# A change to a kernel

A Trainium2 kernel in Tile for eight cores. Each change is traced through the code before it is run; then its result is given, and at the end why.

## The inputs

From the reference program:

~~~python
kernel_name = 'mk_adj_preln_d2_adj_r2_2d1a14'
~~~

The reference program's inputs, by name, type and shape, before any split over the cores:

~~~text
x: bfloat16 [2048, 512]
adj: bfloat16 [2048, 2048]
L0_gnn_W_seq: bfloat16 [512, 512]
L0_gnn_a1: bfloat16 [32]
L0_gnn_a2: bfloat16 [32]
L0_gnn_W_out: bfloat16 [512, 512]
L0_gnn_b_out: bfloat16 [512]
L1_gnn_W: bfloat16 [8, 512, 64]
L1_gnn_a1: bfloat16 [8, 64]
L1_gnn_a2: bfloat16 [8, 64]
L1_gnn_W1: bfloat16 [256, 512]
L1_gnn_b1: bfloat16 [256]
L1_gnn_W2: bfloat16 [128, 256]
L1_gnn_b2: bfloat16 [128]
L1_gnn_W3: bfloat16 [256, 128]
L1_gnn_b3: bfloat16 [256]
L1_gnn_W4: bfloat16 [512, 256]
L1_gnn_b4: bfloat16 [512]
~~~

## The kernel

This version passes the check below. Parts that the changes do not touch are left out, as marked.

~~~python
from contextlib import ExitStack
import concourse.bass as bass
from concourse import mybir
from concourse.replica_groups import get_cc_xor_peer_info
BF = mybir.dt.bfloat16
F16 = mybir.dt.float16
F32 = mybir.dt.float32
U32 = mybir.dt.uint32
AL = mybir.AluOpType
AF = mybir.ActivationFunctionType
AX = mybir.AxisListType
N = 2048
D = 512
NC = 8
CL = 50.0
ALPHA = 0.2
ET = 5
EC = ET * 128
ZC = 80
NS0, NS1 = 32, 8
C0, C1 = NS0 * 8, NS1 * 8
CC = C0 + C1
def input_shard_spec():
    return {}
def kernel(tc, ins, outs):
    nc = tc.nc
    out = outs[0]
    pid = nc.sync.partition_id()
    with ExitStack() as st:
        cp = st.enter_context(tc.tile_pool(name="const", bufs=1))
        wk = st.enter_context(tc.tile_pool(name="work", bufs=2))
        pp = st.enter_context(tc.tile_pool(name="ptile", bufs=3))
        dp = st.enter_context(tc.tile_pool(name="dram", bufs=1, space=bass.MemoryType.DRAM))
        ps = st.enter_context(tc.tile_pool(name="ps", bufs=2, space=bass.MemoryType.PSUM))
        pb = st.enter_context(tc.tile_pool(name="pb", bufs=6, space=bass.MemoryType.PSUM))
        ET_ = mybir.EngineType
        st.enter_context(tc.manual_schedule(engines={ET_.SP, ET_.DVE, ET_.Activation, ET_.PE, ET_.Pool}))
        def big(shape, name, dt=F32):
            return pb.tile(shape, dt, tag="big", name=name)
        def sml(shape, name, dt=F32):
            return ps.tile(shape, dt, tag="ps", name=name)
        wseq = cp.tile([128, 4, D], BF, name="wseq")
        nc.scalar.dma_start(wseq[:], ins["L0_gnn_W_seq"][:, :].rearrange("(k p) d -> p k d", p=128))
        xs = cp.tile([128, 2, D], BF, name="xs")
        xv = ins["x"][:, :].rearrange("(t p c) d -> c p t d", t=2, c=NC)[bass.ds(pid, 1)].squeeze(0)
        nc.sync.dma_start(xs[:], xv)
        ar0 = cp.tile([128, 2, 32], BF, name="ar0")
        nc.scalar.dma_start(ar0[:, 0], ins["L0_gnn_a1"][:].partition_broadcast(128))
        nc.scalar.dma_start(ar0[:, 1], ins["L0_gnn_a2"][:].partition_broadcast(128))
        anat = cp.tile([128, 2, N], BF, name="anat")
        av = ins["adj"][:, :].rearrange("(t p c) j -> c p t j", t=2, c=NC)[bass.ds(pid, 1)].squeeze(0)
        for t in range(2):
            nc.sync.dma_start(anat[:, t], av[:, t])
        ac1 = cp.tile([128, 4, 2], BF, name="ac1")
        w1l = cp.tile([128, 4, 8, 64], BF, name="w1l")
        wout = cp.tile([128, 4, D], BF, name="wout")
        W1n = cp.tile([128, 2, 512], BF, name="W1n")
        W2n = cp.tile([128, 1, 256], BF, name="W2n")
        W3n = cp.tile([128, 2, 128], BF, name="W3n")
        W4n = cp.tile([128, 4, 256], BF, name="W4n")
        bor = cp.tile([1, 512], BF, name="bor")
        b4b = cp.tile([128, 512], BF, name="b4b")
        bcb = cp.tile([128, 5], BF, name="bcb")
        def late_loads():
            nc.gpsimd.memset(w1l[0:1, 0, 0, 0:1], 0.0)
            for k in range(4):
                nc.sync.dma_start(w1l[:, k], ins["L1_gnn_W"][:, k * 128:(k + 1) * 128, :].rearrange("h p d -> p h d"))
            with nc.allow_non_contiguous_dma(reason="column layout"):
                for s, nm in enumerate(("L1_gnn_a1", "L1_gnn_a2")):
                    nc.sync.dma_start(ac1[:, :, s], ins[nm][:, :].flatten().rearrange("(k p) -> p k", p=128))
                for nm, o, n in (("L1_gnn_b1", 0, 2), ("L1_gnn_b2", 2, 1), ("L1_gnn_b3", 3, 2)):
                    nc.sync.dma_start(bcb[:, o:o + n], ins[nm][:].rearrange("(k p) -> p k", p=128))
        def later_loads():
            nc.sync.dma_start(wout[:], ins["L0_gnn_W_out"][:, :].rearrange("(k p) d -> p k d", p=128))
            nc.sync.dma_start(bor[:], ins["L0_gnn_b_out"][:].unsqueeze(0))
            nc.sync.dma_start(W1n[:], ins["L1_gnn_W1"][:, :].rearrange("(t p) k -> p t k", p=128))
            nc.sync.dma_start(W2n[:, 0], ins["L1_gnn_W2"][:, :])
            nc.sync.dma_start(W3n[:], ins["L1_gnn_W3"][:, :].rearrange("(t p) k -> p t k", p=128))
            nc.sync.dma_start(W4n[:], ins["L1_gnn_W4"][:, :].rearrange("(t p) k -> p t k", p=128))
            nc.sync.dma_start(b4b[:], ins["L1_gnn_b4"][:].partition_broadcast(128))
        def iota(dst, pattern, base=0, cm=0):
            nc.gpsimd.iota(dst, pattern=pattern, base=base, channel_multiplier=cm, allow_small_or_imprecise_dtypes=True)
        def blkdiag(H, name):
            dh = D // H
            m = wk.tile([128, 4, H], BF, tag="bm" + name, name=name, bufs=1)
            nc.gpsimd.memset(m[:], 1.0)
            nc.gpsimd.affine_select(out=m[:], in_=m[:], compare_op=AL.is_ge, fill=0.0, base=0, pattern=[[128, 4], [-dh, H]], channel_multiplier=1)
            nc.gpsimd.affine_select(out=m[:], in_=m[:], compare_op=AL.is_ge, fill=0.0, base=dh - 1, pattern=[[-128, 4], [dh, H]], channel_multiplier=-1)
            return m
        def warm(n):
            dps = sml([128, 512], "dps")
            for _ in range(n):
                nc.tensor.matmul(dps[:], lhsT=dum[:, 0:128], rhs=dum[:], start=True, stop=True)
        def tr4(src, name="pt", pool=None):
            pt = (pool or sml)([128, 4, 128], name, BF)
            for k in range(4):
                nc.tensor.transpose(pt[:, k], src[:, k * 128:(k + 1) * 128], ident[:])
            return pt
        def copy(eng, dst, src):
            if eng is nc.scalar:
                eng.copy(dst, src)
            else:
                eng.tensor_copy(dst, src)
        def fold_t(W, k, eng, pool=None):
            pt = tr4(W[:, k], pool=pool)
            wt = wk.tile([128, 4, 128], BF, tag="wt", name="wt", bufs=4)
            copy(eng, wt[:], pt[:])
            return wt
        def fold_m(pw, wt, bl, k):
            for o in range(4):
                nc.tensor.matmul(pw[:, k], lhsT=wt[:, o], rhs=bl[:, o].rearrange("p s h -> p (s h)"), start=(o == 0), stop=(o == 3))
        def fold_out(pw, H, name):
            wa = cp.tile([128, 4, 2, 2 * H], BF, name=name)
            nc.scalar.copy(wa[:, :, 0], pw[:])
            nc.vector.tensor_tensor(wa[:, :, 1], pw[:], wa[:, :, 0], AL.subtract)
            return wa
        def rstd(var, name):
            rs = cp.tile([128, 1], F32, name=name)
            ve = wk.tile([128, 1], F32, tag="ve", name="ve")
            nc.gpsimd.tensor_scalar(ve[:], var, 1e-5, None, AL.add)
            nc.gpsimd.tensor_tensor(rs[:], ve[:], mhalf[:], AL.pow)
            return rs
        def stats(src):
            bst = wk.tile([128, 6], F32, tag="bst", name="bst")
            nc.vector.bn_stats(bst[:], src)
            mv = wk.tile([128, 2], F32, tag="bmv", name="bmv")
            nc.vector.bn_aggr(mv[:], bst[:])
            return mv
        def proj(hT, W, wa, t, H):
            sl = slice(t * 128, (t + 1) * 128)
            psc = sml([128, 2 * H], "psc")
            for k in range(4):
                for s in range(2):
                    nc.tensor.matmul(psc[:], lhsT=hT[:, k, sl], rhs=wa[:, k, s], start=(k == 0 and s == 0), stop=(k == 3 and s == 1))
            pv = big([128, D], "pv")
            for k in range(4):
                nc.tensor.matmul(pv[:], lhsT=hT[:, k, sl], rhs=W[:, k], start=(k == 0), stop=(k == 3))
            return psc, pv
        def payload(pay, rr, pr, rs, t, H):
            psc, pv = pr
            dh = D // H
            HW = H * (dh + 1)
            sc = wk.tile([128, 32], F32, tag="sc", name="sc")
            nc.vector.tensor_scalar(sc[:, 0:2 * H], psc[:], rs[:], None, AL.mult)
            cl = wk.tile([128, 32], F32, tag="cl", name="cl")
            nc.vector.tensor_scalar(cl[:, 0:2 * H], sc[:, 0:2 * H], CL, -CL, AL.min, AL.max)
            vf = pay[:, HW - H:HW]
            nc.scalar.activation(vf, cl[:, H:2 * H], AF.Exp, scale=ALPHA)
            nc.scalar.activation(pay[:, HW:HW + 2 * H].rearrange("p (h u) -> p h u", u=2), cl[:, H:2 * H].unsqueeze(2).to_broadcast([128, H, 2]), AF.Exp, scale=1 - ALPHA)
            nc.scalar.activation(rr[:, t], cl[:, 0:H], AF.Exp, scale=-(1 - ALPHA))
            nc.vector.scalar_tensor_tensor(pay[:, 0:D].rearrange("p (d h) -> p h d", h=H), pv[:].rearrange("p (h d) -> p h d", h=H), rs[:], vf.unsqueeze(2).to_broadcast([128, H, dh]), AL.mult, AL.mult)
        def coll(outs_, n):
            return tc.collective(replica_groups=[list(range(NC))], shared_outs=outs_, sems=n)
        def send(cc, i, dst, src):
            cc.remote_dma_broadcast_einops(dst, src, remote_sem=cc.sems[i], repeat="R p f -> S R p f" if dst.shape[0] == NC else "R p f -> S p R f")
        PW0 = 33 * 16 + 32
        PW1 = 65 * 8 + 16
        ident = cp.tile([128, 128], BF, name="ident")
        nc.gpsimd.memset(ident[:], 0.0)
        nc.gpsimd.affine_select(out=ident[:], in_=ident[:], compare_op=AL.not_equal, fill=1.0, base=0, pattern=[[-1, 128]], channel_multiplier=1)
        m0 = blkdiag(16, "m0")
        dum = cp.tile([128, 512], BF, name="dum")
        nc.vector.memset(dum[:], 0.0)
        ones = cp.tile([128, 256], BF, name="ones")
        nc.vector.memset(ones[:], 1.0)
        mhalf = cp.tile([128, 1], F32, name="mhalf")
        nc.vector.memset(mhalf[:], -0.5)
        wrm = cp.tile([1, 1], F32, name="wrm")
        nc.scalar.activation(wrm[:], ones[0:1, 0:1], AF.Exp)
        warm(8)
        dmask = wk.tile([128, 32], BF, tag="dmask", name="dmask", bufs=1)
        with nc.allow_low_precision("sum of a one-hot row"):
            nc.vector.tensor_reduce(dmask[:], ident[:].rearrange("p (q d) -> p d q", q=4), AX.X, AL.add)
        am = wk.tile([128, 2, 32], BF, tag="am", name="am", bufs=1)
        nc.vector.tensor_tensor(am[:], ar0[:], dmask[:].unsqueeze(1).to_broadcast([128, 2, 32]), AL.mult)
        ac0 = cp.tile([128, 2], F32, name="ac0")
        nc.vector.tensor_reduce(ac0[:], am[:], AX.X, AL.add)
        bl0 = cp.tile([128, 4, 2, 16], BF, name="bl0")
        for s in range(2):
            nc.vector.tensor_scalar(bl0[:, :, s], m0[:], ac0[:, s:s + 1], None, AL.mult)
        tri = cp.tile([128, 128], F32, name="tri")
        nc.gpsimd.memset(tri[:], 1.0)
        nc.gpsimd.affine_select(out=tri[:], in_=tri[:], compare_op=AL.is_gt, fill=0.0, base=0, pattern=[[1, 128]], channel_multiplier=-1)
        iotam = cp.tile([128, 128], BF, name="iotam")
        iota(iotam[:].rearrange("p (a b) -> p a b", a=2), [[0, 2], [1, 64]])
        iotax = cp.tile([128, 128], BF, name="iotax")
        iota(iotax[:].rearrange("p (a b) -> p a b", a=8), [[0, 8], [1, 16]], base=64)
        ev0 = [cp.tile([128, NC, PW0], BF, name=f"ev0{t}") for t in range(2)]
        cctx = coll([e[:] for e in ev0], 2)
        cc = cctx.__enter__()
        hT0 = cp.tile([128, 4, 256], BF, name="hT0")
        wts = [fold_t(wseq, k, nc.vector if k == 0 else nc.scalar, big) for k in range(4)]
        rs0, hrs = [], []
        for t in range(2):
            mv = stats(xs[:, t])
            hr = wk.tile([128, D], BF, tag="hr", name="hr")
            nc.vector.tensor_scalar(hr[:], xs[:, t], mv[:, 0:1], 0.0, AL.subtract, AL.max)
            rs0.append(rstd(mv[:, 1:2], f"rs0{t}"))
            warm(1)
            pth = tr4(hr)
# ... lines 201 to 207 left out
        wa0 = cp.tile([128, 4, 2, 32], BF, name="wa0")
        nc.scalar.copy(wa0[:, :, 0], pw[:])
        nc.vector.tensor_tensor(wa0[:, :, 1], pw[:], wa0[:, :, 0], AL.subtract)
        nc.scalar.copy(hT0[:, :, 128:256], pth[:])
        warm(1)
        keyrow = cp.tile([128, N], F16, name="keyrow")
        iota(keyrow[:].rearrange("p (m c) -> p m c", c=NC), [[1, 256], [256, NC]], base=1)
        r0 = cp.tile([128, 2, 16], BF, name="r0")
        tab0 = dp.tile([N, PW0], BF, name="tab0")
        prj = [proj(hT0, wseq, wa0, t, 16) for t in range(2)]
        for t in range(2):
            pay = cp.tile([128, PW0], BF, name=f"pay0{t}")
            payload(pay, r0, prj[t], rs0[t], t, 16)
            send(cc, t, ev0[t][:], pay[:])
        for t in range(2):
            cc.wait_inc(cc.sems[t], 16, acquire=[ev0[t][:]])
        cctx.__exit__(None, None, None)
        late_loads()
        for t in range(2):
            nc.sync.dma_start(tab0[:].rearrange("(r t p) w -> t p r w", t=2, p=128)[t], ev0[t][:])
        later_loads()
        m8 = cp.tile([128, 8], F32, name="m8")
        nc.gpsimd.memset(m8[:], 1.0)
        nc.gpsimd.affine_select(out=m8[:], in_=m8[:], compare_op=AL.is_ge, fill=0.0, base=0, pattern=[[-16, 8]], channel_multiplier=1)
        nc.gpsimd.affine_select(out=m8[:], in_=m8[:], compare_op=AL.is_ge, fill=0.0, base=15, pattern=[[16, 8]], channel_multiplier=-1)
        iotae = cp.tile([128, EC], F16, name="iotae")
        iota(iotae[:], [[1, EC]])
        iotap1 = cp.tile([128, ET], F32, name="iotap1")
        iota(iotap1[:], [[128, ET]], base=1, cm=1)
        zer = cp.tile([128, CC], F16, name="zer")
        nc.gpsimd.memset(zer[:], 0.0)
        xm1 = cp.tile([128, 2, D], F32, name="xm1")
        for t in range(2):
            nc.gpsimd.tensor_scalar(xm1[:, t], xs[:, t], -1.0, None, AL.add)
        Obf = cp.tile([128, 33, 16], BF, name="Obf")
        nc.gpsimd.memset(Obf[:], 0.0)
        Obx = cp.tile([128, 33, 16], BF, name="Obx")
        bcf = cp.tile([128, 5], F32, name="bcf")
        nc.gpsimd.tensor_copy(bcf[:], bcb[:])
        m1 = blkdiag(8, "m1")
        bl1 = cp.tile([128, 4, 2, 8], BF, name="bl1")
        for s in range(2):
            nc.gpsimd.tensor_tensor(bl1[:, :, s], m1[:], ac1[:, :, s:s + 1].to_broadcast([128, 4, 8]), AL.mult)
        deg = cp.tile([128, 2], F32, name="deg")
        for t in range(2):
            dj = wk.tile([128, N], BF, tag="dj", name="dj", bufs=1)
            nc.scalar.activation(dj[:], anat[:, t], AF.Copy, accum_out=deg[:, t:t + 1])
        cand = cp.tile([128, CC], F16, name="cand")
        key0 = cp.tile([128, N], F16, name="key0")
        nc.vector.tensor_tensor(key0[:], anat[:, 0], keyrow[:], AL.mult)
        for s in range(NS0):
            nc.vector.max(cand[:, s * 8:(s + 1) * 8], key0[:].rearrange("p (k s) -> p s k", s=NS0)[:, s])
        z = cp.tile([128, 2], F32, name="z")
        nc.vector.tensor_scalar(z[:], deg[:], 0.0, None, AL.is_equal)
        zn = cp.tile([128, 1], F32, name="zn")
        nc.vector.tensor_tensor(zn[:], z[:, 0:1], z[:, 1:2], AL.add)
        pzo = sml([128, 1], "pzo")
        nc.tensor.matmul(pzo[:], lhsT=tri[:], rhs=zn[:], start=True, stop=True)
        key1 = cp.tile([128, N], F16, name="key1")
        nc.vector.tensor_tensor(key1[:], anat[:, 1], keyrow[:], AL.mult)
        zoff = cp.tile([128, 2], F32, name="zoff")
        nc.vector.tensor_copy(zoff[:, 0:1], pzo[:])
        nc.vector.tensor_tensor(zoff[:, 1:2], pzo[:], z[:, 0:1], AL.add)
        Zm = cp.tile([128, 2, 128], BF, name="Zm")
        Zx = cp.tile([128, 2, 128], BF, name="Zx")
        for t in range(2):
            nc.vector.tensor_scalar(Zm[:, t], iotam[:], zoff[:, t:t + 1], z[:, t:t + 1], AL.is_equal, AL.mult)
            nc.vector.tensor_scalar(Zx[:, t], iotax[:], zoff[:, t:t + 1], z[:, t:t + 1], AL.is_equal, AL.mult)
        rzb = cp.tile([128, 16 * ZC], BF, name="rzb")
# ... lines 277 to 285 left out
        ZT = cp.tile([128, 2, 2, 128], BF, name="ZT")
# ... lines 287 to 291 left out
        zd = cp.tile([128, 2, 2], BF, name="zd")
        nc.vector.tensor_copy(zd[:], z[:].unsqueeze(2).to_broadcast([128, 2, 2]))
        zT2 = cp.tile([2, 2, 128], BF, name="zT2")
# ... lines 295 to 303 left out
        def chunk_p(jc):
            t, c = jc // 8, jc % 8
            ev = ev0[t]
            P = pp.tile([128, 16 * ZC], BF, tag="P", name="P")
            pd = ev[:, c, 528:560].rearrange("p (h u) -> p h u", u=2).unsqueeze(2)
            for lo, n in ((0, 64), (1024, 16)):
                sl = slice(lo, lo + 16 * n)
                nc.vector.tensor_tensor(P[:, sl].rearrange("p (h y u) -> p h y u", h=16, u=2), rzb[:, sl].rearrange("p (h y u) -> p h y u", h=16, u=2), pd.to_broadcast([128, 16, n // 2, 2]), AL.max)
            Ps[jc] = P
        def chunk_m(jc):
            t, c = jc // 8, jc % 8
            P = Ps[jc]
            vv = ev0[t][:, c, 0:528].rearrange("p (d h) -> p h d", h=16)
            for b in range(8):
                nc.tensor.matmul(Om[b // 4][:, b % 4], lhsT=P[:, 128 * b:128 * b + 128], rhs=vv[:, 2 * b:2 * b + 2], start=(jc == 0 and b % 4 == 0), stop=(jc == 15), skip_group_check=True)
            for b in range(2):
                nc.tensor.matmul(Ox[b][:], lhsT=P[:, 1024 + 128 * b:1152 + 128 * b], rhs=vv[:, 8 * b:8 * b + 8], start=(jc == 0), stop=(jc == 15))
        def chunk(jc):
            chunk_p(jc)
            chunk_m(jc)
        nz = cp.tile([128, CC], F16, name="nz")
        nc.vector.tensor_scalar(nz[:], cand[:], 0.0, None, AL.is_gt)
        cs = cp.tile([128, CC], F16, name="cs")
        nc.vector.tensor_tensor_scan(cs[:], nz[:], zer[:], 0.0, AL.add, AL.add)
        cnt = cp.tile([128, 1], F32, name="cnt")
# ... lines 329 to 331 left out
        csnz = cp.tile([128, CC], F16, name="csnz")
        nc.vector.tensor_tensor(csnz[:], cs[:], nz[:], AL.mult)
        chunk(0)
        off = cp.tile([128, 2], F32, name="off")
        nc.vector.tensor_copy(off[:, 0:1], poff[:])
        nc.vector.tensor_tensor(off[:, 1:2], poff[:], cnt[:], AL.add)
        ra = wk.tile([128, EC], F16, tag="ra", name="ra", bufs=1)
        nc.vector.tensor_scalar(ra[:], iotae[:], off[:, 0:1], None, AL.is_ge)
        offc = cp.tile([128, 2], F16, name="offc")
        nc.vector.tensor_copy(offc[:, 0:1], off[:, 0:1])
        nc.vector.tensor_copy(offc[:, 1:2], cs[:, C0 - 1:C0])
        REh = cp.tile([128, EC], F16, name="REh")
        nc.vector.scalar_tensor_tensor(REh[:], iotae[:], off[:, 1:2], ra[:], AL.is_lt, AL.mult)
        RE = cp.tile([128, EC], BF, name="RE")
        nc.gpsimd.tensor_copy(RE[:], REh[:])
        ids = cp.tile([128, ET], F32, name="ids")
        S = cp.tile([128, ET, 2, 128], BF, name="S")
        te = cp.tile([128, 2, ET], F32, name="te")
        idx = cp.tile([128, ET], U32, name="idx")
        rank = cp.tile([128, ET], F32, name="rank")
# ... lines 352 to 355 left out
        def gmat(k):
            Rk = REh[:, k * 128:(k + 1) * 128]
            pool = sml if k % 2 else big
            g1 = pool([128, CC], "g1")
            nc.tensor.matmul(g1[:], lhsT=Rk, rhs=csnz[:], start=True, stop=True)
            g2 = pool([128, CC], "g2")
            nc.tensor.matmul(g2[:], lhsT=Rk, rhs=cand[:], start=True, stop=True)
            g2s = wk.tile([128, CC], F32, tag="g2s", name="g2s")
            nc.scalar.copy(g2s[:], g2[:])
            gs[k] = g1, g2s
        def gid(k):
            g1, g2s = gs[k]
            junk = wk.tile([128, CC], F32, tag="junk", name="junk", bufs=1)
            nc.vector.scalar_tensor_tensor(junk[:], g1[:], rank[:, k:k + 1], g2s[:], AL.is_equal, AL.mult, accum_out=ids[:, k:k + 1])
# ... lines 370 to 387 left out
        def edge_r(rr, H, name):
            pr = sml([128, ET, 2 * H], "pre")
            for k in range(ET):
                nc.tensor.matmul(pr[:, k], lhsT=RE[:, k * 128:(k + 1) * 128], rhs=rr[:].rearrange("p t h -> p (t h)"), start=True, stop=True)
            re2 = wk.tile([128, 2, ET, 16], F32, tag="re2", name="re2", bufs=1)
            for t in range(2):
                nc.vector.tensor_tensor(re2[:, t, :, 0:H], pr[:, :, t * H:(t + 1) * H], te[:, t].unsqueeze(2).to_broadcast([128, ET, H]), AL.mult)
            re = cp.tile([128, ET, H], BF, name=name)
            nc.vector.tensor_tensor(re[:], re2[:, 0, :, 0:H], re2[:, 1, :, 0:H], AL.add)
            return re
        def gather(table, PW):
            gts = []
            for k in range(ET):
                gt = wk.tile([128, PW0], BF, tag="gt", name="gt", bufs=ET)
                nc.gpsimd.indirect_dma_start(out=gt[:, 0:PW], out_offset=None, in_=table, in_offset=bass.IndirectOffsetOnAxis(ap=idx[:, k:k + 1], axis=0))
                gts.append(gt)
            return gts
        def edges(gts, re, H, num, first=False, mid=None):
            dh = D // H
            HW = H * (dh + 1)
            for k in range(ET):
                if mid is not None and k == ET - 1:
                    mid()
                gt = gts[k]
                w = wk.tile([128, 16], BF, tag="w", name="w", bufs=3)
                nc.vector.tensor_tensor(w[:, 0:H], re[:, k], gt[:, HW:HW + 2 * H:2], AL.max)
                wv = wk.tile([128, 528], BF, tag="wv", name="wv", bufs=4)
                nc.vector.tensor_tensor(wv[:, 0:HW].rearrange("p (d h) -> p d h", h=H), gt[:, 0:HW].rearrange("p (d h) -> p d h", h=H), w[:, 0:H].unsqueeze(1).to_broadcast([128, dh + 1, H]), AL.mult)
                for t in range(2):
                    nc.tensor.matmul(num[t][0][:, 0:272], lhsT=S[:, k, t], rhs=wv[:, 0:272], start=(first and k == 0), stop=(k == ET - 1))
                    nc.tensor.matmul(num[t][1][:, 0:HW - 272], lhsT=S[:, k, t], rhs=wv[:, 272:HW], start=(first and k == 0), stop=(k == ET - 1))
        def normalise(num, H, dst):
            dh = D // H
            d0 = 272 // H
            nB = H * (dh + 1) - 272
            rc = wk.tile([128, 16], F32, tag="rc", name="rc")
            nc.vector.tensor_scalar(rc[:, 0:H], num[1][:, nB - H:nB], 1e-30, None, AL.max)
            rd = wk.tile([128, 16], F32, tag="rd", name="rd")
            nc.vector.reciprocal(rd[:, 0:H], rc[:, 0:H])
            dv = dst[:].rearrange("p (h d) -> p d h", h=H)
            for u, (lo, n) in enumerate(((0, d0), (d0, dh - d0))):
                nc.vector.tensor_tensor(dv[:, lo:lo + n], num[u][:, 0:n * H].rearrange("p (d h) -> p d h", h=H), rd[:, 0:H].unsqueeze(1).to_broadcast([128, n, H]), AL.mult)
        gts0 = gather(tab0[:], PW0)
        oall = [cp.tile([128, NC - 1, D], BF, name=f"oall{t}") for t in range(2)]
        for t in range(2):
            nc.gpsimd.memset(oall[t][:], 0.0)
        tab1 = dp.tile([N, PW1], BF, name="tab1")
        tv1 = tab1[:].rearrange("(r t p) w -> t r p w", t=2, p=128)
        mall = cp.tile([128, NC, 8], BF, name="mall")
        cctx = coll([tv1[0], tv1[1], mall[:]], 3)
        cc = cctx.__enter__()
        chunk(5)
        re0 = edge_r(r0, 16, "re0")
        chunk(6)
        def wT(src, nt, nk, name):
            dst = cp.tile([128, nk, nt * 128], BF, name=name)
            for t in range(nt):
                pt = sml([128, nk, 128], "pt", BF)
                for k in range(nk):
                    nc.tensor.transpose(pt[:, k], src[:, t, k * 128:(k + 1) * 128], ident[:])
                nc.scalar.copy(dst[:, :, t * 128:(t + 1) * 128], pt[:])
            return dst
        for k in range(ET):
            pt = sml([128, 128], "pt2", BF)
            nc.tensor.transpose(pt[:], RE[:, k * 128:(k + 1) * 128], ident[:])
            for t in range(2):
                nc.scalar.mul(S[:, k, t], pt[:], te[:, t, k:k + 1])
            chunk(7 + k)
        w1f = w1l[:].rearrange("p k h d -> p k (h d)")
        wts = []
        wts.append(fold_t(w1f, 0, nc.scalar))
        wts.append(fold_t(w1f, 1, nc.scalar))
        chunk(12)
        wts.append(fold_t(w1f, 2, nc.scalar))
        wts.append(fold_t(w1f, 3, nc.scalar))
        chunk(13)
        pw = sml([128, 4, 16], "pw")
        for k in range(4):
            fold_m(pw, wts[k], bl1, k)
# ... lines 467 to 471 left out
        for u in range(2):
            for hh in range(2):
                pp_ = slice(hh * 64, hh * 64 + 64)
                nc.scalar.copy(Obv[pp_, :, 4 * u:4 * u + 4, hh].rearrange("p d b -> p b d"), Om[u][pp_, :, hh * 33:(hh + 1) * 33])
        for u in range(2):
            nc.vector.tensor_tensor(Obx[:, :, 8 * u:8 * u + 8].rearrange("p d h -> p h d"), Ox[u][:], m8[:].unsqueeze(2).to_broadcast([128, 8, 33]), AL.mult)
        num0 = [[big([128, 272], "num") for _ in range(2)] for _ in range(2)]
        for t in range(2):
            for u, (lo, hi) in enumerate(((0, 272), (272, 528))):
                nc.tensor.matmul(num0[t][u][:, 0:hi - lo], lhsT=ZT[:, 0, t], rhs=Obf[:].rearrange("p d h -> p (d h)")[:, lo:hi], start=True, stop=False)
                nc.tensor.matmul(num0[t][u][:, 0:hi - lo], lhsT=ZT[:, 1, t], rhs=Obx[:].rearrange("p d h -> p (d h)")[:, lo:hi], start=False, stop=False)
        edges(gts0, re0, 16, num0)
        hidT = cp.tile([128, 4, 256], BF, name="hidT")
        x1 = cp.tile([128, 2, D], F32, name="x1")
        hT1 = cp.tile([128, 4, 256], BF, name="hT1")
        rs1, hr1 = [], []
        warm(4)
        for t in range(2):
            hid = wk.tile([128, D], BF, tag="hr", name="hid")
            normalise(num0[t], 16, hid)
            pth = tr4(hid)
            nc.scalar.copy(hidT[:, :, t * 128:(t + 1) * 128], pth[:])
            warm(1)
        pos, exs, t1s = [], [], []
        for t in range(2):
            po = big([128, D], "po")
            nc.tensor.matmul(po[:], lhsT=ones[0:1, 0:128], rhs=bor[:], start=True, stop=False)
            for k in range(4):
                nc.tensor.matmul(po[:], lhsT=hidT[:, k, t * 128:(t + 1) * 128], rhs=wout[:, k], start=False, stop=(k == 3))
            ng = wk.tile([128, D], F32, tag="ng", name="ng")
            nc.scalar.activation(ng[:], po[:], AF.Relu, scale=-1.0)
            ex = wk.tile([128, D], F32, tag="ex", name="ex")
            nc.scalar.activation(ex[:], ng[:], AF.Exp, scale=-1.0)
            t1 = wk.tile([128, D], F32, tag="t1", name="t1")
# ... lines 506 to 508 left out
            if t == 0:
                sm0 = wk.tile([128, 1], F32, tag="sm", name="sm")
                nc.vector.scalar_tensor_tensor(x1[:, 0], t1[:], 0.0, ex[:], AL.add, AL.add, accum_out=sm0[:])
        for t in range(2):
            if t == 0:
                sm = sm0
            else:
                sm = wk.tile([128, 1], F32, tag="sm", name="sm")
                nc.vector.scalar_tensor_tensor(x1[:, 1], t1s[1][:], 0.0, exs[1][:], AL.add, AL.add, accum_out=sm[:])
            mn = wk.tile([128, 1], F32, tag="mn", name="mn")
            nc.vector.tensor_scalar(mn[:], sm[:], 1.0 / D, None, AL.mult)
            mm = wk.tile([128, 1], F32, tag="mm", name="mm")
            nc.vector.tensor_scalar(mm[:], sm[:], -1.0 / D, None, AL.mult)
            hr = cp.tile([128, D], BF, name=f"hr1{t}")
            nc.vector.tensor_scalar(hr[:], x1[:, t], mn[:], 0.0, AL.subtract, AL.max)
            hr1.append(hr)
            warm(2)
            sq = wk.tile([128, D], F32, tag="ng", name="sq")
            va = wk.tile([128, 1], F32, tag="va", name="va")
            nc.scalar.activation(sq[:], x1[:, t], AF.Square, bias=mm[:], accum_out=va[:])
            rs = cp.tile([128, 1], F32, name=f"rs1{t}")
            ve = wk.tile([128, 1], F32, tag="ve", name="ve")
            nc.gpsimd.tensor_scalar(ve[:], va[:], 1.0 / D, 1e-5, AL.mult, AL.add)
            nc.gpsimd.tensor_tensor(rs[:], ve[:], mhalf[:], AL.pow)
            rs1.append(rs)
            pth = tr4(hr)
            nc.vector.tensor_copy(hT1[:, :, t * 128:(t + 1) * 128], pth[:])
        r1 = cp.tile([128, 2, 8], BF, name="r1")
        prj = [proj(hT1, w1f, wa1, t, 8) for t in range(2)]
        for t in range(2):
            pay = cp.tile([128, PW1], BF, name=f"pay1{t}")
            payload(pay, r1, prj[t], rs1[t], t, 8)
            send(cc, t, tv1[t], pay[:])
        rhs_ = []
        for t in range(2):
            rh = wk.tile([128, 2], BF, tag="rh", name="rh")
            nc.vector.tensor_copy(rh[:, 0:1], rs1[t][:])
            nc.vector.tensor_tensor(rh[:, 1:2], rs1[t][:], rh[:, 0:1], AL.subtract)
            rhs_.append(rh)
        pm = sml([128, 4, 2], "pm")
        for k in range(4):
            for t in range(2):
                nc.tensor.matmul(pm[:, k], lhsT=hr1[t][:, k * 128:(k + 1) * 128], rhs=rhs_[t][:], start=(t == 0), stop=(t == 1))
        hs = cp.tile([128, 4], F32, name="hs")
        nc.vector.tensor_reduce(hs[:], pm[:], AX.X, AL.add)
        pay2 = cp.tile([128, 2, 4], BF, name="pay2")
        nc.vector.tensor_copy(pay2[:, 0], hs[:])
        nc.vector.tensor_tensor(pay2[:, 1], hs[:], pay2[:, 0], AL.subtract)
        send(cc, 2, mall[:], pay2[:].rearrange("p s g -> p (s g)"))
        for t in range(2):
            cc.wait_inc(cc.sems[t], 16, acquire=[tv1[t]])
        cc.wait_inc(cc.sems[2], 16, acquire=[mall[:]])
        cctx.__exit__(None, None, None)
        re1 = edge_r(r1, 8, "re1")
        W1T = wT(W1n, 2, 4, "W1T")
        W2T = wT(W2n, 1, 2, "W2T")
# ... lines 565 to 568 left out
        x1b = cp.tile([128, 2, D], F32, name="x1b")
        for t in range(2):
            nc.gpsimd.tensor_tensor(x1b[:, t], x1[:, t], b4b[:], AL.add)
        cctx = coll([e[:] for e in oall], 2)
        cc = cctx.__enter__()
        msum = cp.tile([128, 4], F32, name="msum")
        nc.vector.tensor_reduce(msum[:], mall[:].rearrange("p r (s g) -> p g r s", s=2), AX.XY, AL.add)
        mhl = cp.tile([128, 4, 2], BF, name="mhl")
        nc.vector.tensor_scalar(mhl[:, :, 0], msum[:], 1.0 / N, None, AL.mult)
        nc.vector.scalar_tensor_tensor(mhl[:, :, 1], msum[:], 1.0 / N, mhl[:, :, 0], AL.mult, AL.subtract)
        pmr = sml([2, D], "pmr")
        for k in range(4):
            nc.tensor.matmul(pmr[:], lhsT=mhl[:, k], rhs=w1f[:, k], start=(k == 0), stop=(k == 3))
        mrow = cp.tile([2, 520], BF, name="mrow")
        nc.vector.memset(mrow[:, 512:520], 0.5)
        nc.scalar.copy(mrow[:, 0:512].rearrange("p (d h) -> p h d", h=8), pmr[:].rearrange("p (h d) -> p h d", h=8))
        num1 = [[big([128, 272], "num") for _ in range(2)] for _ in range(2)]
        def mean_rows():
            for t in range(2):
                nc.tensor.matmul(num1[t][0][:], lhsT=zT2[:, t], rhs=mrow[:, 0:272], start=False, stop=False)
                nc.tensor.matmul(num1[t][1][:, 0:248], lhsT=zT2[:, t], rhs=mrow[:, 272:520], start=False, stop=False)
        edges(gts1, re1, 8, num1, first=True, mid=mean_rows)
        warm(6)
        encT = cp.tile([128, 4, 256], BF, name="encT")
        hvs, exs = [], []
        for t in range(2):
            hv = wk.tile([128, D], F32, tag="t1", name="hv")
            normalise(num1[t], 8, hv)
            ng = wk.tile([128, D], F32, tag="ng", name="ng")
            nc.scalar.activation(ng[:], hv[:], AF.Relu, scale=-1.0)
            ex = wk.tile([128, D], F32, tag="ex", name="ex")
# ... lines 600 to 602 left out
        def enc(t):
            en = wk.tile([128, D], BF, tag="hr", name="en")
            nc.vector.scalar_tensor_tensor(en[:], exs[t][:], -1.0, hvs[t][:], AL.add, AL.max)
            pth = tr4(en)
            nc.scalar.copy(encT[:, :, t * 128:(t + 1) * 128], pth[:])
        def ffn(wt, src, nk, m_tiles, bo, y, t):
            sl = slice(t * 128, (t + 1) * 128)
            for m in range(m_tiles):
                py = sml([128, 128], "py")
                for k in range(nk):
                    nc.tensor.matmul(py[:], lhsT=wt[:, k, m * 128:(m + 1) * 128], rhs=src[:, k, sl], start=(k == 0), stop=(k == nk - 1))
                if m == 0:
                    nc.scalar.activation(y[:, m, sl], py[:], AF.Relu, bias=bcf[:, bo + m:bo + m + 1])
                else:
                    nc.vector.tensor_scalar(y[:, m, sl], py[:], bcf[:, bo + m:bo + m + 1], 0.0, AL.add, AL.max)
        y1 = cp.tile([128, 2, 256], BF, name="y1")
        y2 = cp.tile([128, 1, 256], BF, name="y2")
        y3 = cp.tile([128, 2, 256], BF, name="y3")
        ob = cp.tile([128, 2, D], BF, name="ob")
# ... lines 622 to 630 left out
        for t in range(2):
# ... lines 632 to 634 left out
            for k in range(2):
                nc.tensor.matmul(py[:], lhsT=y3[:, k, t * 128:(t + 1) * 128], rhs=W4T[:, k], start=(k == 0), stop=(k == 1))
            nc.vector.tensor_tensor(ob[:, t], py[:], x1b[:, t], AL.add)
        for arm in tc.SwitchCoreId([mybir.EngineType.Pool]):
            rank_ = arm.logical % NC
            if rank_:
                to = get_cc_xor_peer_info(arm.logical, rank_, node_id_4=arm.node_id_4)
                for t in range(2):
                    cc.remote_dma(oall[t][:, rank_ - 1], ob[:, t], remote_sem=cc.sems[t], pid=to.peer_pid, routing_id=to.peer_routing_id, dma_engine_mask=to.peer_dma_mask)
            else:
                cc.wait_entry_barrier(synchronizes=[oall[0][:]])
                n = sum(bin(get_cc_xor_peer_info(arm.logical + r, r, node_id_4=arm.node_id_4).peer_dma_mask).count("1") for r in range(1, NC))
                for t in range(2):
                    cc.wait_inc(cc.sems[t], n, acquire=[oall[t][:]])
        cctx.__exit__(None, None, None)
        for t in range(2):
            nc.sync.dma_start(ov[t][:, 0:1], ob[:, t:t + 1])
        for t in range(2):
            nc.sync.dma_start(ov[t][:, 1:NC], oall[t][:])
~~~

## The check

Each version is built for the chip and then run in the instruction-level simulator with its race detector on. The run must end, and the outputs must be finite and agree with the reference within bounds. A version can fail by a data race, a semaphore race, a deadlock, NaN or inf, wrong values, a read of memory that it has not written, or a refusal by the build. The simulator fills memory that was never written with NaN and refuses most reads of bytes that still belong to an earlier tile. Tile gives a tile its slot at its first write; tiles of one tag take their slots in the order in which the code first writes them, while other ready work may be reordered; a deadlock over slots is found when the kernel is built.

## Change 1, to the kernel above

~~~diff
--- before.py
+++ after.py
@@ -20,12 +20,183 @@
 NS0, NS1 = 32, 8
 C0, C1 = NS0 * 8, NS1 * 8
 CC = C0 + C1
+def dense(tc, ins, out):
+    nc = tc.nc
+    with ExitStack() as st:
+        cp = st.enter_context(tc.tile_pool(name="dc", bufs=1))
+        wk = st.enter_context(tc.tile_pool(name="dw", bufs=1))
+        dp = st.enter_context(tc.tile_pool(name="dd", bufs=1, space=bass.MemoryType.DRAM))
+        ps = st.enter_context(tc.tile_pool(name="dps", bufs=2, space=bass.MemoryType.PSUM))
+        identf = cp.tile([128, 128], F32, name="didf")
+        nc.gpsimd.memset(identf[:], 0.0)
+        nc.gpsimd.affine_select(out=identf[:], in_=identf[:], compare_op=AL.not_equal, fill=1.0, base=0, pattern=[[-1, 128]], channel_multiplier=1)
+        ident = cp.tile([128, 128], BF, name="did")
+        nc.vector.tensor_copy(ident[:], identf[:])
+        mh = cp.tile([128, 1], F32, name="dmh")
+        nc.vector.memset(mh[:], -0.5)
+        x1D = dp.tile([N, D], F32, name="dx1")
+        def transposed(src, n):
+            dst = wk.tile([128, n, 128], BF, tag=f"tr{n}", name="dtr", bufs=2)
+            for g in range(0, n, 4):
+                m = min(4, n - g)
+                pt = ps.tile([128, 4, 128], BF, tag="tp", name="dtp")
+                for k in range(m):
+                    nc.tensor.transpose(pt[:, k], src[:, (g + k) * 128:(g + k + 1) * 128], ident[:])
+                nc.scalar.copy(dst[:, g:g + m], pt[:, 0:m])
+            return dst
+        def weights_t(nm, nt, nk):
+            dst = cp.tile([128, nk, nt * 128], BF, name="dwT" + nm)
+            for t in range(nt):
+                w = wk.tile([128, nk * 128], BF, tag=f"wl{nk}", name="dwl")
+                nc.sync.dma_start(w[:], ins["L1_gnn_" + nm][t * 128:(t + 1) * 128, :])
+                nc.vector.tensor_copy(dst[:, :, t * 128:(t + 1) * 128], transposed(w, nk)[:])
+            return dst
+        def elu(dst, src):
+            ng = wk.tile([128, D], F32, tag="ng", name="dng")
+            nc.vector.tensor_scalar(ng[:], src, 0.0, None, AL.min)
+            nc.scalar.activation(ng[:], ng[:], AF.Exp)
+            nc.vector.scalar_tensor_tensor(dst, ng[:], -1.0, src, AL.add, AL.max)
+        wout = cp.tile([128, 4, D], BF, name="dwout")
+        nc.sync.dma_start(wout[:], ins["L0_gnn_W_out"][:, :].rearrange("(k p) d -> p k d", p=128))
+        bo = cp.tile([128, D], BF, name="dbo")
+        nc.sync.dma_start(bo[:], ins["L0_gnn_b_out"][:].partition_broadcast(128))
+        b4 = cp.tile([128, D], BF, name="db4")
+        nc.sync.dma_start(b4[:], ins["L1_gnn_b4"][:].partition_broadcast(128))
+        WT = [weights_t("W1", 2, 4), weights_t("W2", 1, 2), weights_t("W3", 2, 1), weights_t("W4", 4, 2)]
+        bcb = cp.tile([128, 5], BF, name="dbcb")
+        with nc.allow_non_contiguous_dma(reason="column layout"):
+            for nm, o, n in (("b1", 0, 2), ("b2", 2, 1), ("b3", 3, 2)):
+                nc.sync.dma_start(bcb[:, o:o + n], ins["L1_gnn_" + nm][:].rearrange("(k p) -> p k", p=128))
+        bc = cp.tile([128, 5], F32, name="dbc")
+        nc.vector.tensor_copy(bc[:], bcb[:])
+        for layer, H in ((0, 16), (1, 8)):
+            dh = D // H
+            xin, xdt = (ins["x"], BF) if layer == 0 else (x1D, F32)
+            W = cp.tile([128, 4, D], BF, name=f"dW{layer}")
+            ar = cp.tile([128, 2, D], BF, name=f"dar{layer}")
+            for k in range(4):
+                sl = slice(k * 128, (k + 1) * 128)
+                if layer == 0:
+                    nc.sync.dma_start(W[:, k], ins["L0_gnn_W_seq"][sl, :])
+                else:
+                    nc.sync.dma_start(W[:, k].rearrange("p (h d) -> p h d", h=8), ins["L1_gnn_W"][:, sl, :].rearrange("h p d -> p h d"))
+            for s, nm in enumerate(("a1", "a2")):
+                if layer == 0:
+                    for h in range(16):
+                        nc.sync.dma_start(ar[:, s, h * 32:(h + 1) * 32], ins["L0_gnn_" + nm][:].partition_broadcast(128))
+                else:
+                    nc.sync.dma_start(ar[:, s], ins["L1_gnn_" + nm][:, :].flatten().partition_broadcast(128))
+            aD = dp.tile([N, H], F32, name=f"da{layer}")
+            bD = dp.tile([H, N], F32, name=f"db{layer}")
+            vD = dp.tile([N, D], BF, name=f"dv{layer}")
+            with tc.For_i(0, N, 128) as i:
+                xt = wk.tile([128, D], xdt, tag=f"xt{layer}", name="dxt")
+                nc.sync.dma_start(xt[:], xin[bass.ds(i, 128), :])
+                bst = wk.tile([128, 6], F32, tag="bst", name="dbst")
+                nc.vector.bn_stats(bst[:], xt[:])
+                mv = wk.tile([128, 2], F32, tag="mv", name="dmv")
+                nc.vector.bn_aggr(mv[:], bst[:])
+                rs = wk.tile([128, 1], F32, tag="rs", name="drs")
+                nc.gpsimd.tensor_scalar(rs[:], mv[:, 1:2], 1e-5, None, AL.add)
+                nc.gpsimd.tensor_tensor(rs[:], rs[:], mh[:], AL.pow)
+                hf = wk.tile([128, D], F32, tag="hf", name="dhf")
+                nc.vector.tensor_scalar(hf[:], xt[:], mv[:, 0:1], rs[:], AL.subtract, AL.mult)
+                h = wk.tile([128, D], BF, tag="hb", name="dh")
+                nc.vector.tensor_scalar(h[:], hf[:], 0.0, None, AL.max)
+                hT = transposed(h, 4)
+                pv = ps.tile([128, D], F32, tag="pv", name="dpv")
+                for k in range(4):
+                    nc.tensor.matmul(pv[:], lhsT=hT[:, k], rhs=W[:, k], start=(k == 0), stop=(k == 3))
+                v = wk.tile([128, D], BF, tag="vb", name="dvb")
+                nc.scalar.copy(v[:], pv[:])
+                nc.sync.dma_start(vD[bass.ds(i, 128), :], v[:])
+                sc = wk.tile([128, 2, H], F32, tag=f"sc{layer}", name="dsc")
+                for s in range(2):
+                    pr = wk.tile([128, D], F32, tag="hf", name="dpr")
+                    nc.vector.tensor_tensor(pr[:], pv[:], ar[:, s], AL.mult)
+                    nc.vector.tensor_reduce(sc[:, s], pr[:].rearrange("p (h d) -> p h d", h=H), AX.X, AL.add)
+                nc.sync.dma_start(aD[bass.ds(i, 128), :], sc[:, 0])
+                pbT = ps.tile([H, 128], F32, tag="po", name="dpbT")
+                nc.tensor.transpose(pbT[:], sc[:, 1], identf[:])
+                bT = wk.tile([H, 128], F32, tag=f"bT{layer}", name="dbT")
+                nc.vector.tensor_copy(bT[:], pbT[:])
+                nc.sync.dma_start(bD[:, bass.ds(i, 128)], bT[:])
+            V = cp.tile([128, 16, D], BF, name=f"dV{layer}")
+            nc.sync.dma_start(V[:], vD[:].rearrange("(j p) d -> p j d", p=128))
+            with tc.For_i(0, N, 128) as i:
+                adj = wk.tile([128, N], BF, tag="adj", name="dadj")
+                nc.sync.dma_start(adj[:], ins["adj"][bass.ds(i, 128), :])
+                at = wk.tile([128, H], F32, tag=f"at{layer}", name="dat")
+                nc.sync.dma_start(at[:], aD[bass.ds(i, 128), :])
+                xt = wk.tile([128, D], xdt, tag=f"xt{layer}", name="dxt")
+                nc.sync.dma_start(xt[:], xin[bass.ds(i, 128), :])
+                md = wk.tile([128, N], F32, tag="md", name="dmd")
+                if layer == 0:
+                    nc.vector.tensor_scalar(md[:], adj[:], -1.0, 65500.0, AL.add, AL.mult)
+                else:
+                    nc.vector.tensor_scalar(adj[:], adj[:], 0.0, None, AL.is_gt)
+                    nc.vector.tensor_scalar(md[:], adj[:], -1.0, 9000000000000000.0, AL.add, AL.mult)
+                hid = wk.tile([128, D], F32, tag="hid", name="dhid")
+                for h in range(H):
+                    s_ = wk.tile([128, N], F32, tag="s", name="ds")
+                    nc.sync.dma_start(s_[:], bD[h, :].partition_broadcast(128))
+                    nc.vector.tensor_scalar(s_[:], s_[:], at[:, h:h + 1], None, AL.add)
+                    nc.vector.scalar_tensor_tensor(s_[:], s_[:], ALPHA, s_[:], AL.mult, AL.max)
+                    if layer == 1:
+                        nc.vector.tensor_tensor(s_[:], s_[:], adj[:], AL.mult)
+                    nc.vector.tensor_tensor(s_[:], s_[:], md[:], AL.add)
+                    mx = wk.tile([128, 1], F32, tag="mx", name="dmx")
+                    nc.vector.tensor_reduce(mx[:], s_[:], AX.X, AL.max, negate=True)
+                    p = wk.tile([128, N], BF, tag="p", name="dp")
+                    sm = wk.tile([128, 1], F32, tag="sm", name="dsm")
+                    nc.scalar.activation(p[:], s_[:], AF.Exp, bias=mx[:], accum_out=sm[:])
+                    pT = transposed(p, 16)
+                    po = ps.tile([128, dh], F32, tag="po", name="dpo")
+                    for j in range(16):
+                        nc.tensor.matmul(po[:], lhsT=pT[:, j], rhs=V[:, j, h * dh:(h + 1) * dh], start=(j == 0), stop=(j == 15))
+                    rc = wk.tile([128, 1], F32, tag="rc", name="drc")
+                    nc.vector.reciprocal(rc[:], sm[:])
+                    nc.vector.tensor_scalar(hid[:, h * dh:(h + 1) * dh], po[:], rc[:], None, AL.mult)
+                hb = wk.tile([128, D], BF, tag="hb", name="dhb")
+                if layer == 0:
+                    nc.vector.tensor_copy(hb[:], hid[:])
+                    hT = transposed(hb, 4)
+                    pv = ps.tile([128, D], F32, tag="pv", name="dpv")
+                    for k in range(4):
+                        nc.tensor.matmul(pv[:], lhsT=hT[:, k], rhs=wout[:, k], start=(k == 0), stop=(k == 3))
+                    nc.vector.tensor_tensor(hid[:], pv[:], bo[:], AL.add)
+                    el = wk.tile([128, D], F32, tag="hf", name="del")
+                    elu(el[:], hid[:])
+                    nc.vector.tensor_tensor(el[:], el[:], xt[:], AL.add)
+                    nc.sync.dma_start(x1D[bass.ds(i, 128), :], el[:])
+                else:
+                    elu(hb[:], hid[:])
+                    y = transposed(hb, 4)
+                    for u, (nk, nm, o) in enumerate(((4, 2, 0), (2, 1, 2), (1, 2, 3))):
+                        z = wk.tile([128, nm, 128], BF, tag=f"y{u}", name="dy")
+                        for m in range(nm):
+                            py = ps.tile([128, 128], F32, tag="po", name="dpy")
+                            for k in range(nk):
+                                nc.tensor.matmul(py[:], lhsT=WT[u][:, k, m * 128:(m + 1) * 128], rhs=y[:, k], start=(k == 0), stop=(k == nk - 1))
+                            nc.vector.tensor_scalar(z[:, m], py[:], bc[:, o + m:o + m + 1], 0.0, AL.add, AL.max)
+                        y = z
+                    pv = ps.tile([128, D], F32, tag="pv", name="dpv")
+                    for k in range(2):
+                        nc.tensor.matmul(pv[:], lhsT=y[:, k], rhs=WT[3][:, k], start=(k == 0), stop=(k == 1))
+                    el = wk.tile([128, D], F32, tag="hf", name="del")
+                    nc.vector.tensor_tensor(el[:], pv[:], b4[:], AL.add)
+                    ob = wk.tile([128, D], BF, tag="vb", name="dob")
+                    nc.vector.tensor_tensor(ob[:], el[:], xt[:], AL.add)
+                    nc.sync.dma_start(out[bass.ds(i, 128), :], ob[:])
 def input_shard_spec():
     return {}
 def kernel(tc, ins, outs):
     nc = tc.nc
     out = outs[0]
     pid = nc.sync.partition_id()
+    fp = tc.tile_pool(name="flag", bufs=1)
+    fpool = fp.__enter__()
+    flag = fpool.tile([1, 1], mybir.dt.int32, name="flag")
     with ExitStack() as st:
         cp = st.enter_context(tc.tile_pool(name="const", bufs=1))
         wk = st.enter_context(tc.tile_pool(name="work", bufs=2))
@@ -136,6 +307,10 @@
             for k in range(4):
                 nc.tensor.matmul(pv[:], lhsT=hT[:, k, sl], rhs=W[:, k], start=(k == 0), stop=(k == 3))
             return psc, pv
+        fl = cp.tile([128, 56], F32, name="fl")
+        def clamped(sc, cl, t, H):
+            o = 32 + t * 8 if H == 8 else t * 16
+            nc.gpsimd.tensor_tensor(fl[:, o:o + H], sc[:, H:2 * H], cl[:, H:2 * H], AL.subtract)
         def payload(pay, rr, pr, rs, t, H):
             psc, pv = pr
             dh = D // H
@@ -149,6 +324,7 @@
             nc.scalar.activation(pay[:, HW:HW + 2 * H].rearrange("p (h u) -> p h u", u=2), cl[:, H:2 * H].unsqueeze(2).to_broadcast([128, H, 2]), AF.Exp, scale=1 - ALPHA)
             nc.scalar.activation(rr[:, t], cl[:, 0:H], AF.Exp, scale=-(1 - ALPHA))
             nc.vector.scalar_tensor_tensor(pay[:, 0:D].rearrange("p (d h) -> p h d", h=H), pv[:].rearrange("p (h d) -> p h d", h=H), rs[:], vf.unsqueeze(2).to_broadcast([128, H, dh]), AL.mult, AL.mult)
+            return sc, cl
         def coll(outs_, n):
             return tc.collective(replica_groups=[list(range(NC))], shared_outs=outs_, sems=n)
         def send(cc, i, dst, src):
@@ -214,11 +390,14 @@
         iota(keyrow[:].rearrange("p (m c) -> p m c", c=NC), [[1, 256], [256, NC]], base=1)
         r0 = cp.tile([128, 2, 16], BF, name="r0")
         tab0 = dp.tile([N, PW0], BF, name="tab0")
+        scl = []
         prj = [proj(hT0, wseq, wa0, t, 16) for t in range(2)]
         for t in range(2):
             pay = cp.tile([128, PW0], BF, name=f"pay0{t}")
-            payload(pay, r0, prj[t], rs0[t], t, 16)
+            scl.append(payload(pay, r0, prj[t], rs0[t], t, 16))
             send(cc, t, ev0[t][:], pay[:])
+        for t in range(2):
+            clamped(*scl[t], t, 16)
         for t in range(2):
             cc.wait_inc(cc.sems[t], 16, acquire=[ev0[t][:]])
         cctx.__exit__(None, None, None)
@@ -252,6 +431,7 @@
         for t in range(2):
             dj = wk.tile([128, N], BF, tag="dj", name="dj", bufs=1)
             nc.scalar.activation(dj[:], anat[:, t], AF.Copy, accum_out=deg[:, t:t + 1])
+        deq = cp.tile([128, 2], F32, name="deq")
         cand = cp.tile([128, CC], F16, name="cand")
         key0 = cp.tile([128, N], F16, name="key0")
         nc.vector.tensor_tensor(key0[:], anat[:, 0], keyrow[:], AL.mult)
@@ -433,7 +613,19 @@
             nc.gpsimd.memset(oall[t][:], 0.0)
         tab1 = dp.tile([N, PW1], BF, name="tab1")
         tv1 = tab1[:].rearrange("(r t p) w -> t r p w", t=2, p=128)
-        mall = cp.tile([128, NC, 8], BF, name="mall")
+        mall = cp.tile([128, NC, 10], BF, name="mall")
+        pay2 = cp.tile([128, 10], BF, name="pay2")
+        nc.gpsimd.memset(pay2[:], 0.0)
+        fs = cp.tile([128, 4], F32, name="fs")
+        fa = cp.tile([128, 1], F32, name="fa")
+        nc.gpsimd.tensor_tensor(fs[:, 0:1], deg[:, 0:1], deg[:, 1:2], AL.add)
+        nc.gpsimd.tensor_tensor(fs[:, 1:2], deq[:, 0:1], deq[:, 1:2], AL.add)
+        nc.gpsimd.tensor_tensor(fs[:, 2:3], zoff[:, 1:2], z[:, 1:2], AL.add)
+        for u in range(2):
+            nc.gpsimd.tensor_tensor(fl[:, 48 + u:49 + u], fs[:, u:u + 1], cnt[:], AL.subtract)
+        nc.gpsimd.tensor_scalar(fl[:, 50:51], fs[:, 2:3], -float(ZC), 0.0, AL.add, AL.max)
+        nc.gpsimd.tensor_scalar(fl[:, 51:52], off[:, 1:2], -float(EC), 0.0, AL.add, AL.max)
+        nc.gpsimd.memset(fl[:, 52:56], 0.0)
         cctx = coll([tv1[0], tv1[1], mall[:]], 3)
         cc = cctx.__enter__()
         chunk(5)
@@ -453,6 +645,9 @@
             for t in range(2):
                 nc.scalar.mul(S[:, k, t], pt[:], te[:, t, k:k + 1])
             chunk(7 + k)
+        for t in range(2):
+            dj = wk.tile([128, N], BF, tag="dj", name="dj", bufs=1)
+            nc.scalar.activation(dj[:], anat[:, t], AF.Square, accum_out=deq[:, t:t + 1])
         w1f = w1l[:].rearrange("p k h d -> p k (h d)")
         wts = []
         wts.append(fold_t(w1f, 0, nc.scalar))
@@ -537,7 +732,7 @@
         prj = [proj(hT1, w1f, wa1, t, 8) for t in range(2)]
         for t in range(2):
             pay = cp.tile([128, PW1], BF, name=f"pay1{t}")
-            payload(pay, r1, prj[t], rs1[t], t, 8)
+            scl.append(payload(pay, r1, prj[t], rs1[t], t, 8))
             send(cc, t, tv1[t], pay[:])
         rhs_ = []
         for t in range(2):
@@ -551,10 +746,14 @@
                 nc.tensor.matmul(pm[:, k], lhsT=hr1[t][:, k * 128:(k + 1) * 128], rhs=rhs_[t][:], start=(t == 0), stop=(t == 1))
         hs = cp.tile([128, 4], F32, name="hs")
         nc.vector.tensor_reduce(hs[:], pm[:], AX.X, AL.add)
-        pay2 = cp.tile([128, 2, 4], BF, name="pay2")
-        nc.vector.tensor_copy(pay2[:, 0], hs[:])
-        nc.vector.tensor_tensor(pay2[:, 1], hs[:], pay2[:, 0], AL.subtract)
-        send(cc, 2, mall[:], pay2[:].rearrange("p s g -> p (s g)"))
+        nc.vector.tensor_copy(pay2[:, 0:4], hs[:])
+        nc.vector.tensor_tensor(pay2[:, 4:8], hs[:], pay2[:, 0:4], AL.subtract)
+        for t in range(2):
+            clamped(*scl[2 + t], t, 8)
+        fj = wk.tile([128, 56], F32, tag="fj", name="fj")
+        nc.vector.tensor_scalar(fj[:], fl[:], 0.0, 0.0, AL.not_equal, AL.add, accum_out=fa[:])
+        nc.vector.tensor_copy(pay2[:, 8:9], fa[:])
+        send(cc, 2, mall[:], pay2[:])
         for t in range(2):
             cc.wait_inc(cc.sems[t], 16, acquire=[tv1[t]])
         cc.wait_inc(cc.sems[2], 16, acquire=[mall[:]])
@@ -572,7 +771,7 @@
         cctx = coll([e[:] for e in oall], 2)
         cc = cctx.__enter__()
         msum = cp.tile([128, 4], F32, name="msum")
-        nc.vector.tensor_reduce(msum[:], mall[:].rearrange("p r (s g) -> p g r s", s=2), AX.XY, AL.add)
+        nc.vector.tensor_reduce(msum[:], mall[:, :, 0:8].rearrange("p r (s g) -> p g r s", s=2), AX.XY, AL.add)
         mhl = cp.tile([128, 4, 2], BF, name="mhl")
         nc.vector.tensor_scalar(mhl[:, :, 0], msum[:], 1.0 / N, None, AL.mult)
         nc.vector.scalar_tensor_tensor(mhl[:, :, 1], msum[:], 1.0 / N, mhl[:, :, 0], AL.mult, AL.subtract)
@@ -651,3 +850,12 @@
             nc.sync.dma_start(ov[t][:, 0:1], ob[:, t:t + 1])
         for t in range(2):
             nc.sync.dma_start(ov[t][:, 1:NC], oall[t][:])
+        flr = cp.tile([128, 1], BF, name="flr")
+        nc.vector.tensor_reduce(flr[:], mall[:, :, 8], AX.X, AL.max)
+        pf = sml([1, 1], "pf")
+        nc.tensor.matmul(pf[:], lhsT=flr[:], rhs=ones[:, 0:1], start=True, stop=True)
+        nc.vector.tensor_scalar(flag[:], pf[:], 1.0, None, AL.min)
+    use = nc.values_load(flag[0:1, 0:1], min_val=0, max_val=1)
+    with tc.If(use > 0):
+        dense(tc, ins, out)
+    fp.__exit__(None, None, None)
~~~

### Trace

1. Hunks in order.
 - A new function `dense` is added: its own pools `dc`, `dw`, `dd`, `dps`, DRAM tiles, and `For_i` loops.
 - `kernel` opens pool `flag` and makes a [1,1] int32 tile.
 - `fl` [128,56] F32 and `clamped` are added. The latter is a Pool subtract into columns 0-15, 16-31 (H=16) or 32-39, 40-47 (H=8).
 - `payload` now returns `sc, cl`.
 - The layer-0 payload loop collects `scl`, then calls `clamped` twice.
 - `deq` [128,2] F32 is allocated after the `deg` loop.
 - `mall` becomes [128,8,10]. `pay2` moves up with a memset, and `fs`, `fa` and Pool arithmetic on `deg`, `deq`, `zoff`, `z`, `cnt`, `off` are added before the second collective.
 - After the `chunk(7 + k)` loop, a Square pass over `anat` writes `deq`.
 - The layer-1 payload appends to `scl`.
 - The old `pay2` writes become flat columns 0-3 and 4-7. A count goes to column 8, and the send carries 10 columns.
 - `msum` reads columns 0-7 of `mall`.
 - At the end come `flr`, `pf`, `flag`, `values_load`, and an `If` around `dense`.

2. `clamped` for layer 0. Tags `sc` and `cl` sit in `wk`, with bufs=2. Trip t=0 takes one slot of each and t=1 the other. Are both still live when `clamped(*scl[0], 0, 16)` runs? The next `sc` tile is first written in layer 1, after these reads in code order, so the later slot release depends on them. The operands are [128,16] F32 in SBUF, which Pool may read. Columns read are `H:2*H` = 16-31, written by `sc[:, 0:2 * H]` and by the `cl` clamp, both of width 32. The layer-0 calls are sound.

3. `clamped` for layer 1. `scl[2]` and `scl[3]` occupy the two slots, and no third `sc` follows. Width is 16, and columns 8-15 are read, which were written. Offsets are 32+0 and 32+8, so `fl` is filled through column 47. Columns 48 and 49 come from the `u` loop, 50 and 51 from the two `tensor_scalar` calls, and 52-55 from the memset. Every one of the 56 columns has a writer before the `fj` instruction; whether those writers have good inputs is a separate matter.

4. Inputs of the Pool arithmetic in the hunk at the `mall` allocation. Taking each name in turn:
 - `deg`: both columns written by `accum_out=deg[:, t:t + 1]` much earlier. Written.
 - `zoff`: columns 0 and 1 written by the copy from `pzo` and the add with `z[:, 0:1]`. Written.
 - `z`: written by the `is_equal` line. Written.
 - `cnt`: allocated after `cs`; its writer is in lines left out, but the passing code already reads it in `off[:, 1:2]` before this point.
 - `off`: both columns written just after `chunk(0)`. Written.
 - `deq`: read by `nc.gpsimd.tensor_tensor(fs[:, 1:2], deq[:, 0:1], deq[:, 1:2], AL.add)`.

5. Who writes `deq` before that read? The tile is made by `deq = cp.tile([128, 2], F32, name="deq")`, which writes nothing. The name is new in this change, so no unchanged line, printed or left out, can write it. The only writer in the diff is `nc.scalar.activation(dj[:], anat[:, t], AF.Square, accum_out=deq[:, t:t + 1])`.

6. Positions of the two. The reader stands in the hunk at new line 613, before `cctx = coll([tv1[0], tv1[1], mall[:]], 3)` and before `chunk(5)`. The writer stands in the hunk at new line 645, after the loop `for k in range(ET)` that ends with `chunk(7 + k)`, thus after chunks 5 through 11. Both are straight Python statements in one body, not deferred inside a function called later. In traced order the read comes first, and the write follows by a long stretch.

7. Could dependency tracking turn this round? Dependencies follow the access history in program order, so a read with no earlier write gains no read-after-write edge. The later Square is ordered after the read, as a write-after-read. Also `manual_schedule` names Pool and Activation among its engines. Nothing can put the Square before the Pool add. The tile gets its slot only at its first write, so at the read it has none or has bytes nobody filled. Either way this is a read of memory never written, on every schedule.

8. What the value would do if the read were let through. The bytes are NaN, `fs[:, 1:2]` is NaN, and `fl[:, 49:50]` is NaN. `not_equal` against 0 would then count it, so `fa` would be at least 1 and `dense` would be taken. NaN might therefore never reach an output, but the read itself is what the check refuses first.

9. `dj` in the new Square loop. Tag `dj` has bufs=1, and its earlier two uses are over by then. `anat` is in `cp` and stays live. No slot cycle arises.

10. `pay2` and `mall`. The memset fills 10 columns, then 0-3, 4-7 and 8 are written, leaving 9 at zero. The send source is [128,10] and the destination [128,8,10], matching the pattern used before. `mall[:, :, 0:8].rearrange("p r (s g) -> p g r s", s=2)` gives s=2, g=4, as the old layout did.

11. The tail. `flr` is [128,1] BF, reduced by max over 8 ranks. `pf` is a [1,1] PSUM tile, from a matmul with K=128 and bf16 operands on both sides. `flag` is written by VectorE from PSUM into SBUF, legal. All cores receive all counts, so they should choose the same branch. The `mall` reads follow the second collective's wait.

12. `dense` in brief. PSUM: tags `tp`, `pv`, `po` with bufs=2 make 6 of 8 banks, after the `st` pools close. Each pool tile fits one bank: [128,512] F32 is 2 KiB. `transposed` writes the first `m` of 4 groups and reads the same `m`. In the Python `h` loop, `s_` is written by DMA before use. Nothing here comes before the read in step 5 in time.

13. Weighing. The `deq` read precedes its only write on every schedule. It happens early in the run, before the second collective and long before the fallback. Forecast: the version should fail on a read of a tile that has not been written, reported either by the build or by the simulator; NaN further on is the less likely label.

Verdict before the run: it reads memory that it has not written, or goes out of bounds (chance of passing: 3 in 100).

### Result

The version read memory that it had not written, or went out of bounds.

~~~text
concourse.bass_interp.WorkerFailure: Worker process crashed during simulation: 1 (exit code 1), 2 (exit code 1), 3 (exit code 1), 4 (exit code 1), 5 (exit code 1), 6 (exit code 1), 7 (exit code 1), 8 (exit code 1)
Worker 1 raised RuntimeError: Attempt to read data for sbuf tensor deq_382 (id: 74) accessed memory that's uninitialized
(The other workers' errors are in this exception's `raised`, and on stderr.)
~~~

## Trying a fix

Steps 5 to 7 found this fault: the message's sbuf tensor `deq_382` is `deq`, read uninitialized by the Pool add into `fs[:, 1:2]`. A repair must place that read after Square; moving the consumers keeps Square behind the chunks, where change 1 put it.

~~~diff
--- before.py
+++ after.py
@@ -620,8 +620,5 @@
         fa = cp.tile([128, 1], F32, name="fa")
         nc.gpsimd.tensor_tensor(fs[:, 0:1], deg[:, 0:1], deg[:, 1:2], AL.add)
-        nc.gpsimd.tensor_tensor(fs[:, 1:2], deq[:, 0:1], deq[:, 1:2], AL.add)
         nc.gpsimd.tensor_tensor(fs[:, 2:3], zoff[:, 1:2], z[:, 1:2], AL.add)
-        for u in range(2):
-            nc.gpsimd.tensor_tensor(fl[:, 48 + u:49 + u], fs[:, u:u + 1], cnt[:], AL.subtract)
         nc.gpsimd.tensor_scalar(fl[:, 50:51], fs[:, 2:3], -float(ZC), 0.0, AL.add, AL.max)
         nc.gpsimd.tensor_scalar(fl[:, 51:52], off[:, 1:2], -float(EC), 0.0, AL.add, AL.max)
@@ -649,4 +646,7 @@
             dj = wk.tile([128, N], BF, tag="dj", name="dj", bufs=1)
             nc.scalar.activation(dj[:], anat[:, t], AF.Square, accum_out=deq[:, t:t + 1])
+        nc.gpsimd.tensor_tensor(fs[:, 1:2], deq[:, 0:1], deq[:, 1:2], AL.add)
+        for u in range(2):
+            nc.gpsimd.tensor_tensor(fl[:, 48 + u:49 + u], fs[:, u:u + 1], cnt[:], AL.subtract)
         w1f = w1l[:].rearrange("p k h d -> p k (h d)")
         wts = []
~~~

Both columns of `deq` are now written before the Pool add, and `fl` columns 48 and 49 are still written before `fj`. No tile or byte is added. Pool waits for the Square pass, which waits for nothing later on Pool, so no cycle arises. The remaining risk is a fault hidden until now: the flag's load, the `If` around `dense`, or a false count that sends the run into `dense`. That risk is moderate. Chance of passing: 80 in 100.

The patched version passed the check.

The run confirms that the read of `deq` now follows its writer; the patched version was not run on a chip. The patch cures the fault and keeps all of change 1. It gives up only the early place of one Pool add and two Pool subtractions, and the subtraction for `u` = 0 did not need `deq`. Moving the Square loop up beside the `deg` loop would be another place to mend. The pass does not show whether `dense` was taken.

## Why change 1 failed

The rule that decides the case comes from the stated check: memory never written may as a rule not be read. Tile takes its dependencies from program order, so a later write cannot supply an earlier read. Before the change neither `deq` nor its reader existed, and the neighbouring `deg` had its writer ahead of its readers.

On a chip (not run) the read would return whatever those bytes held, so column 49 of `fl`, and with it the choice of `dense`, would rest on stale data: real harm to the flag, though the fallback's effect on the output is not shown.

The trace in hindsight. The forecast was right. Steps 5 and 6 decided it, and step 7 adds that tracking cannot reverse the order. Step 7 left open whether the tile had a slot at the read, and step 13 whether the build or the simulator would report it; the error came during simulation, so the build did not object. Step 8's NaN path was never reached. Step 4 rested on left-out lines for the writer of `cnt`. Step 12's 6 banks recount as three tags times 2. The patched version's pass supports the moved lines and the tail in the simulator, but does not show that the body of `dense` ran.

To carry over. When a change adds a tile and a read of it, check that every byte the read takes has a writer before the read in program order, since dependency tracking orders a later write behind that read.
